# A change to a kernel

A Trainium2 kernel in raw Bass. Each change is traced through the code before it is run; then its result is given, and at the end why.

## The inputs

From the reference program:

~~~python
kernel_name = 'mk_seq_postln_d1_jaxref_r8_d2a42f'
~~~

The reference program's inputs, by name, type and shape:

~~~text
L0_attn_x: float32 [16, 256, 128]
L0_attn_Wq: float32 [128, 128]
L0_attn_Wk: float32 [32, 128]
L0_attn_Wv: float32 [32, 128]
L0_attn_Wg: float32 [32, 128]
L0_attn_Wo: float32 [128, 128]
L0_attn_q_gain: float32 [16]
L0_attn_lambda_param: float32 [16]
L0_ffn_cn_w1: float32 [128, 128]
L0_ffn_cn_b1: float32 [128]
L0_ffn_cn_w2: float32 [128, 64]
L0_ffn_cn_b2: float32 [64]
L0_ffn_cn_w3: float32 [64, 32]
L0_ffn_cn_b3: float32 [32]
L0_ffn_cn_w4: float32 [32, 1]
L0_ffn_cn_b4: float32 [1]
L0_ffn_gc_w1: float32 [128, 64]
L0_ffn_gc_b1: float32 [64]
L0_ffn_gc_w2: float32 [64, 32]
L0_ffn_gc_b2: float32 [32]
L0_ffn_gc_w3: float32 [32, 1]
L0_ffn_gc_b3: float32 [1]
L0_ffn_adaptive_range: float32 [1]
~~~

## The kernel

This version passes the check below. Parts that the changes do not touch are left out, as marked.

~~~python
import concourse.bass as bass
from concourse import mybir
from contextlib import ExitStack
F32 = mybir.dt.float32
BF16 = mybir.dt.bfloat16
I32 = mybir.dt.int32
ALU = mybir.AluOpType
ACT = mybir.ActivationFunctionType
AX = mybir.AxisListType
BATCH, SEQ, DIM = 16, 256, 128
HEADS, G, HD = 16, 4, 8
R = HEADS // G
HALF = HD // 2
T = SEQ // 128
KV = G * HD
QK = DIM + KV
PROJ = DIM + 3 * KV
SLOTS = 8
OUTROW = HALF + 1
PAD = 3 * OUTROW
VWIDTH = PAD + 32
SAFE_GAIN = 8.0
FUTURE = -1e30
CYCLES = 3
TOK = BATCH * SEQ
NEWTON = 2
ROOT_BITS = float(0x5F3759DF)
LN_EPS = 1e-5
TINY = 1e-15
RMS_EPS = 1.1920928955078125e-07
KINDS = [(0, 0), (0, 1), (1, 1)]
DIAGONAL = (0, 2)
PAIRS = G // 2
EDGE = 64
QUARTER = 32
PAST, LATE, MIDDLE = range(3)
TILES = ([(PAST, s, h) for s in range(2) for h in range(PAIRS)] + [(LATE, s, h) for s in range(2) for h in range(PAIRS)]
         + [(MIDDLE, None, None)])
TILE_BUFFER = (0, 1, 2, 0, 1, 2, 0, 1, 2)
TILE_BEFORE = (6, 7, 8, 0, 1, 2, 3, 4, 5)
MIX_PAD = OUTROW
MIX_WIDTH = MIX_PAD + 32
MIXES = 3
MIX_MIDDLE = 2
STORED_QUARTERS = ((0, 1, 2, 3), (3, 2, 1, 0))
TOKEN_QUARTERS = ((2, 1, 0, 3), (0, 1, 2, 3))
MASKS = 2 * 128 + 2 * EDGE + 128
BLOCKS = len(KINDS) * R * 2
def reach(eng, sem, n):
    if not isinstance(n, int) or n > 0:
        eng.wait_ge(sem, n)
def reach_alone(eng, sem, n, zeros_ready):
    eng.wait_ge(zeros_ready, 1)
    reach(eng, sem, n)
def block_batches(j, spread):
    c, m = divmod(j, 2)
    return [4 * c + (2 * n + m if spread else 2 * m + n) for n in range(2)]
def block_of(tile, h, j, spread):
    c, m = divmod(j, 2)
    at = h * TOK // 2 + c * 4 * SEQ
    half = tile[:, at:at + 4 * SEQ]
    if spread:
        return half.rearrange("p (a m n) -> p m a n", a=2, m=2)[:, m, :, :]
    return half.rearrange("p (m a n) -> p m a n", a=2, m=2)[:, m, :, :]
def enters_spread(u):
    return u // 2 % 2 == 1
def leaves_spread(u):
    return not enters_spread(u)
def block_kernel(nc, A, out):
    ctx = ExitStack()
    with ctx:
        def sb(name, shape, dt=F32):
            return ctx.enter_context(nc.sbuf_tensor(name, shape, dt))
        def ps(name, shape, dt=F32):
            return ctx.enter_context(nc.psum_tensor(name, shape, dt))
        def sem(name):
            return ctx.enter_context(nc.semaphore(name))
# ... lines 78 to 119 left out
        NQ = T * R * 2 * G
        NK = T * 2 * G
# ... lines 122 to 149 left out
        X = sb("X", [128, TOK])
        Y = sb("Y", [128, TOK])
# ... lines 152 to 191 left out
        S = [ps(f"S{i}", [128, 2, R * 128]) for i in range(3)]
        O = ps("O", [128, R * 128])
        M = ps("M", [128, 512])
        MB, MA, MC = S[2][:, 0, :], S[2][:, 1, :], M[:, :]
        Z_BANKS = (MB, MA, O[:, :], MC)
        BACK_BANKS = (S[1][:, 0, :], S[1][:, 1, :], S[0][:, 0, :], S[0][:, 1, :], MB, MA, O[:, :], MC)
        def back_chunk(f, t):
            bank = BACK_BANKS[0 if f == 7 and t >= 2 else f]
            return bank[:, t * 128:(t + 1) * 128]
        TURN_BANKS = (O[:, :].bitcast(BF16), S[2][:, 1, :].bitcast(BF16))
        KEY_BANK = S[2][:, 0, :].bitcast(BF16)
        MAX_BANKS = (S[1][:, 0, :], S[1][:, 1, :])
        MAX_TURN_BANKS = tuple(bank.bitcast(BF16) for bank in MAX_BANKS)
# ... lines 205 to 220 left out
        exp_done = [sem(f"exp_done_{n}") for n in range(len(TILES))]
        pv_done = [sem(f"pv_done_{m}") for m in range((len(TILES) + 1) // 2)]
        h1_done = [sem(f"h1_done{c}") for c in range(2)]
        gelu1_done = [sem(f"gelu1_done{c}") for c in range(2)]
# ... lines 225 to 243 left out
        def cycles(half_cycle):
            for u in range(2, 2 * CYCLES):
                half_cycle(u, u % 2)
        @block.sync
        def _(sp):
# ... lines 249 to 258 left out
            def load_projected(n, p):
                src = A["xT"][n + 2]
                sp.wait_ge(n_["proj_done"], n + 1)
                sp.dma_start(xT_in[p][:, :], src).then_inc(xT_loaded[p], 16)
            def load_residual(n, p):
                res = A["x"][n + 2].rearrange("(t p) d -> p t d", p=128)
                sp.wait_ge(n_["summed_done"], n + 1)
                sp.dma_start(x_res[p][:, :, :], res).then_inc(res_loaded[p], 16)
            def swap_halves(u, j):
                h = u % 2
                to, of = block_of(Y, h, j, leaves_spread(u)), block_of(X, h, j, leaves_spread(u))
                sp.wait_ge(X_done[j], u + 1)
                sp.dma_start(to[0:64], of[64:128]).then_inc(Y_loaded[h][j], 16)
                sp.dma_start(to[64:128], of[0:64]).then_inc(Y_loaded[h][j], 16)
            def swap_first(start, count):
                at = slice(start, start + 512)
                to_low, to_high, of_low, of_high = Y[0:64, at], Y[64:128, at], X0[0:64, at], X0[64:128, at]
                sp.wait_ge(n_["X0_ready"], count * 2)
                reach(sp, n_["first_Y_loaded"], (count - 1) * 32)
                sp.dma_start(to_low, of_high).then_inc(n_["first_Y_loaded"], 16)
                sp.dma_start(to_high, of_low).then_inc(n_["first_Y_loaded"], 16)
            def turn_parts(b):
                p = b % 2
                sp.wait_ge(n_["parts_ready"], b + 1)
                if b >= 2:
                    sp.wait_ge(scores_done[len(TILES) - 1], b - 1)
                sp.dma_start(qk[p][:, :, :], parts[:, :, :, :].rearrange("p u s d -> p (u s d)"), transpose=True)\
                  .then_inc(n_["qk_turned"], 16)
# ... lines 287 to 292 left out
            def load_weights(part):
                for dst, name in loads[3 * part:3 * part + 3]:
                    sp.dma_start(dst, A[name]).then_inc(n_["ffn_loaded"], 16)
# ... lines 296 to 298 left out
            for s in range(BATCH - 2):
                if s + 2 < BATCH - 2:
                    load_projected(s + 2, s % 2)
                if s >= 5 and s % 2 == 1:
                    swap_first(512 * (s // 2 - 2), s // 2 - 1)
                if s == 4:
# ... lines 305 to 328 left out
        def _(pe):
            def project(b, p, half_b):
                reach(pe, n_["qkvg_ready"], b)
                reach(pe, n_["summed_done"], b - 3)
                pe.wait_ge(xT_loaded[p], (half_b + 1) * 16)
                for t in range(T):
                    mm = pe.matmul(M[:, t * PROJ:(t + 1) * PROJ], xT_in[p][:, t * 128:(t + 1) * 128], w_proj[:, :],
                                   start=True, stop=True)
                mm.then_inc(n_["proj_done"], 1)
            def turn_queries(b, t, parts_in="parts_ready", turned="turned", banks=TURN_BANKS):
                if parts_in is not None:
                    pe.wait_ge(n_[parts_in], b + 1)
                bank = banks[t]
                for n in range(R * 2):
                    u = (t * R * 2 + n) * G
                    mm = pe.transpose(bank[:, n * 128:(n + 1) * 128],
                                      parts[:, u:u + G, :, :].rearrange("p u s d -> p (u s d)"), ident16[:, :])
                mm.then_inc(n_[f"q{t}_{turned}"], 1)
            def turn_first_keys():
                for n in range(T * 2):
                    u = NQ + n * G
                    mm = pe.transpose(KEY_BANK[:, n * 128:(n + 1) * 128],
                                      parts[:, u:u + G, :, :].rearrange("p u s d -> p (u s d)"), ident16[:, :])
                mm.then_inc(n_["k_turned"], 1)
            def keep_awake(count):
                pe.wait_ge(n_["warm_ready"], 1)
                for _ in range(count):
                    pe.matmul(S[0][:, 0, :], warm[:, 0:128], warm[:, :], start=True, stop=True)
            def operands_turned(b):
                if isinstance(b, int) and b == 0:
                    pe.wait_ge(n_["k_ready"], 2)
                    pe.wait_ge(n_["q0_ready"], 1)
                    pe.wait_ge(n_["q1_ready"], 2)
                else:
                    pe.wait_ge(n_["qk_turned"], b * 16)
            def past_operands_turned(b):
                if isinstance(b, int) and b == 0:
                    pe.wait_ge(n_["k_ready"], 1)
                    pe.wait_ge(n_["q1_ready"], 1)
                else:
                    pe.wait_ge(n_["qk_turned"], b * 16)
            def group_rows(g):
                return slice(32 * g, 32 * g + 32)
            def blocks_for_maximum(b, p):
                operands_turned(b)
                reach(pe, exp_done[7], b)
                for k, (kt, qt) in enumerate(KINDS):
                    for n in range(R * 2):
# ... lines 377 to 380 left out
                        for g in range(G):
# ... lines 382 to 385 left out
                            mm = pe.matmul(cols, qT[p][group_rows(g), qt, r, s, :], kT[p][group_rows(g), kt, s, :],
                                           start=True, stop=k not in DIAGONAL)
                            if k in DIAGONAL:
                                mm = pe.matmul(cols, ident16[:, :], future16[:, qt, :], start=False, stop=True)
# ... lines 390 to 392 left out
            def halves(t):
                return slice(EDGE * t, EDGE * t + EDGE)
            def quarters(p, rows, t, s):
                return qT[p][rows, t, :, s, :].rearrange("p r (e n) -> p e r n", e=4)
            def past_scores(p, bank, s, h):
                for j in range(2):
                    rows = group_rows(2 * h + j)
                    q = qT[p][rows, 1, :, s, :].rearrange("p r (e n) -> p r e n", e=4)[:, :, ::-1, :]
                    mm = pe.matmul(bank[:, j, :], kT[p][rows, 0, s, :], q, start=True, stop=True)
                return mm
            def late_quarter(p, n, e):
                _, s, h = TILES[n]
                for t in range(T):
                    at = t * 256 + e * 128
                    for j in range(2):
                        rows = group_rows(2 * h + j)
                        pe.matmul(S[TILE_BUFFER[n]][:, j, at:at + 128], kT[p][rows, t, s, :],
                                  quarters(p, rows, t, s)[:, 1 - e if t else 2 + e],
                                  start=e == 0 and t == 0, stop=False, skip_group_check=True)
            def first_quarter(p, n):
                _, s, h = TILES[n]
# ... lines 414 to 429 left out
            def middle_part(p, n, h):
                for s in range(2):
                    for t in range(T):
                        for j in range(2):
                            rows = group_rows(2 * h + j)
                            at = (2 * h + s) * 128
                            pe.matmul(S[TILE_BUFFER[n]][halves(t), j, at:at + 128], kT[p][rows, t, s, halves(t)],
                                      quarters(p, rows, t, s)[:, 1 + t], start=s == 0, stop=False, skip_group_check=True)
            def middle_mask(n, h):
                for j in range(2):
                    rows = halves(j)
                    quarter = ident16[rows, EDGE * j:EDGE * j + QUARTER].rearrange("p (o n) -> p o n", o=1)\
                        .broadcast_to([EDGE, 2 * R, QUARTER])
                    mm = pe.matmul(S[TILE_BUFFER[n]][:, j, h * 256:(h + 1) * 256], middle16[rows, :], quarter,
                                   start=False, stop=True, skip_group_check=True)
                return mm
            def bank_free(b, n):
                before = TILE_BEFORE[n]
                if before < n:
                    pe.wait_ge(exp_done[before], b + 1)
                else:
                    reach(pe, exp_done[before], b)
            def past_pair(b, p, n, general):
                if n == 0:
                    past_operands_turned(b)
                    if general:
                        pe.wait_ge(n_["q0_ready_max"], b + 1)
                        pe.wait_ge(n_["q1_ready_max"], b + 1)
                for m in (n, n + 1):
                    _, s, h = TILES[m]
                    if m == 2 and isinstance(b, int) and b == 0:
                        pe.wait_ge(n_["q1_ready"], 2)
                    bank_free(b, m)
                    past_scores(p, S[TILE_BUFFER[m]], s, h).then_inc(scores_done[m], 1)
            def late_pair(b, p, n):
                for m in (n, n + 1):
                    bank_free(b, m)
                for m in (n, n + 1):
                    late_quarter(p, m, 0)
                for m in (n, n + 1):
                    first_quarter(p, m)
                for m in (n, n + 1):
                    late_quarter(p, m, 1)
                for m in (n, n + 1):
                    late_mask(m)
            def middle_half(b, p, n, h):
                if h == 0:
                    bank_free(b, n)
                else:
                    pe.wait_ge(n_["middle_half_done"], b + 1)
                middle_part(p, n, h)
                middle_mask(n, h).then_inc(scores_done[n] if h == 1 else n_["middle_half_done"], 1)
            def weigh(b, p, m):
                if m == 0:
                    pe.wait_ge(n_["values_ready"], b + 1)
                    reach(pe, n_["o_turned"], b)
                if m == 2:
                    pe.wait_ge(n_["mixed_ready"], b + 1)
                for n in (2 * m, 2 * m + 1):
                    if n < len(TILES):
                        pe.wait_ge(exp_done[n], b + 1)
                s = m % 2
                if m < 2:
                    at = PAD - OUTROW * (2 + s)
                    for g in range(G):
                        mm = pe.matmul(O[32 * g:32 * g + 32, :], values[p][:, 0, g, s, at:at + 32], probs_past[:, s, g, :],
                                       start=m == 0, stop=False)
                elif m < 4:
                    for t in range(T):
                        for e in range(2):
                            to = 3 if e == 1 else 2 * t
                            for g in range(G):
                                if e == 1:
                                    at = PAD - OUTROW * (2 * t + s)
                                    weights = values[p][:, t, g, s, at:at + 32]
                                else:
                                    at = MIX_PAD - OUTROW * s
                                    weights = mixed[p][:, t, g, s, at:at + 32]
                                mm = pe.matmul(O[32 * g:32 * g + 32, :].rearrange("p (r n) -> p r n", r=R)[:, :, QUARTER * to:QUARTER * to + QUARTER],
                                               weights, probs_late[:, s, g, t * 256 + e * 128:t * 256 + e * 128 + 128],
                                               start=False, stop=False)
                else:
                    for s in range(2):
                        at = MIX_PAD - OUTROW * s
                        for g in range(G):
                            mm = pe.matmul(O[32 * g:32 * g + 32, :].rearrange("p (r n) -> p r n", r=R)[:, :, QUARTER:2 * QUARTER],
                                           mixed[p][:, MIX_MIDDLE, g, s, at:at + 32], probs_middle[:, g % 2, g // 2, s, :],
                                           start=False, stop=s == 1)
                mm.then_inc(pv_done[m], 1)
            def output_projection(b, project_more, bank=M):
                pe.wait_ge(n_["w_out_step_done"], 3)
                pe.wait_ge(n_["headsT_ready"], b + 1)
                reach(pe, n_["X0_ready"], b - 1)
                if project_more:
                    pe.wait_ge(n_["qkvg_ready"], b + 4)
                for t in range(T):
                    mm = pe.matmul(bank[:, t * 128:(t + 1) * 128], headsT[:, t * 128:(t + 1) * 128], w_out[:, :],
                                   start=True, stop=True)
                mm.then_inc(n_["projected"], 1)
            def turn_x1(b, project_more, bank=M):
                pe.wait_ge(n_["x1_ready"], b + 1)
                reach(pe, n_["summed_done"], b + 2 if not isinstance(b, int) or b < BATCH - 1 else BATCH)
                if project_more:
                    pe.wait_ge(n_["qkvg_ready"], b + 6)
                for t in range(T):
                    mm = pe.transpose(bank[:, t * 128:(t + 1) * 128], x1[:, t, :], ident[:, :])
                mm.then_inc(n_["x1_turned"], 1)
            def attend(b, p, half_b, general):
                first, last = (isinstance(b, int) and b == n for n in (0, BATCH - 1))
                project_more = not last and not (isinstance(b, int) and b == BATCH - 2)
                if last:
                    weigh(b - 1, 1 - p, 3)
                    weigh(b - 1, 1 - p, 4)
                past_pair(b, p, 0, general)
                if not first:
                    if not last:
                        weigh(b - 1, 1 - p, 3)
                        weigh(b - 1, 1 - p, 4)
                else:
                    if not general:
                        turn_queries(0, 0)
                    project(2, 0, 1)
                    pe.wait_ge(n_["k_ready"], 2)
                past_pair(b, p, 2, general)
                if project_more and not first:
                    project(b + 2, p, half_b + 1)
                if first:
                    operands_turned(0)
                weigh(b, p, 0)
                late_pair(b, p, 4)
                if not isinstance(b, int) or b >= 3:
                    turn_x1(b - 3, project_more)
                weigh(b, p, 1)
                late_pair(b, p, 6)
                weigh(b, p, 2)
                middle_half(b, p, 8, 0)
                middle_half(b, p, 8, 1)
                if not first:
                    output_projection(b - 1, project_more)
                if general and not last:
                    blocks_for_maximum(b + 1, 1 - p)
            def attention(general):
                keep_awake(4)
                pe.wait_ge(n_["ident16_ready"], 2)
                pe.wait_ge(n_["first_parts_ready"], 3)
                turn_first_keys()
                turn_queries(0, 1, None)
                if general:
                    turn_queries(0, 0)
                    blocks_for_maximum(0, 0)
                batches(pe, lambda b, p, half_b: attend(b, p, half_b, general))
            keep_awake(6)
            pe.wait_ge(n_["w_proj_loaded"], 16)
            project(0, 0, 0)
            keep_awake(2)
            project(1, 1, 0)
            pe.wait_ge(n_["bounded_ready"], 1)
            is_bounded = pe.value_load(bounded[0:1, 0:1], min_val=0, max_val=1)
            keep_awake(4)
            with pe.If(is_bounded < 1):
                attention(True)
            with pe.Else():
                attention(False)
            def dense1(u, h, first, *blocks):
                for j in blocks:
                    c = j // 2
                    if u == 0:
                        pe.wait_ge(exp_done[6 + c], BATCH)
                    elif c == 0:
                        pe.wait_ge(gelu2_done[j], u)
                    else:
                        pe.wait_ge(gelu1_done[1], u)
                    if not first:
                        pe.wait_ge(X_done[j], u - 1)
                    elif u == 1:
                        pe.wait_ge(n_["X0_ready"], (10, 12, BATCH, BATCH)[j])
                    mm = pe.matmul(S[c][:, j % 2, :], cn_w1[:, :], block_of(X0 if first else X, h, j, enters_spread(u)),
                                   start=True, stop=True)
                    if j % 2 == 1:
                        mm.then_inc(h1_done[c], 1)
            def dense2(u, c):
                pe.wait_ge(gelu1_done[c], u + 1)
                pe.wait_ge(gelu1_done[0], u + 1)
                bank = S[0][:, c, :]
                for j in range(2):
                    mm = pe.matmul(bank[64 * j:64 * j + 64, :], cn_w2[:, :], h1[:, (2 * c + j) * 512:(2 * c + j + 1) * 512],
                                   start=True, stop=True)
                mm.then_inc(h2_done[c], 1)
            def dense3(u):
                for c in range(2):
                    pe.wait_ge(gelu2_done[c], u + 1)
                for j in range(2):
                    reach(pe, tanh_done[j], u)
                for c in range(2):
                    for half in range(2):
# ... lines 625 to 656 left out
            def half_cycle(u, h):
                dense1(u, h, False, 0)
                dense3(u - 1)
                dense1(u, h, False, 1)
                spread_z(u - 1)
                dense1(u, h, False, 2, 3)
                dense2(u, 0)
                dense2(u, 1)
            def chunk(tile, f, t):
                return block_of(tile, f // 4, f % 4, True)[:, t // 2, t % 2 * 128:t % 2 * 128 + 128]
            def turn_sums(f):
                pe.wait_ge(X_done[f], 2 * CYCLES - 1)
                pe.wait_ge((gelu1_done[1], gelu1_done[1], gelu2_done[0], gelu2_done[1])[f], 2 * CYCLES)
                for t in range(4):
                    mm = pe.transpose(back_chunk(f, t), chunk(X, f, t), ident[:, :])
                mm.then_inc(n_["turned_back"], 1)
            def turn_states(f):
                pe.wait_ge(tanh_done[f - 4], 2 * CYCLES)
                if f == 7:
                    pe.wait_ge(n_["result_ready"], 1)
                for t in range(4):
                    fresh = t == 0 or f == 7 and t == 2
                    pe.matmul(back_chunk(f, t), chunk(X0, f, t), ident[:, :], start=fresh, stop=False)
                    pe.matmul(back_chunk(f, t), chunk(X, f, t), ident[:, :], start=False, stop=False)
            def turn_product(f):
                pe.wait_ge(n_["gain_diag_ready"], 1)
                pe.wait_ge(cY_done[f - 4], 2 * CYCLES)
                for t in range(4):
                    whole = t == 3 or f == 7 and t == 1
                    mm = pe.matmul(back_chunk(f, t), cY[:, f - 4, t * 128:(t + 1) * 128], gain_diag[:, :], start=False, stop=whole)
                mm.then_inc(n_["turned_back"], 1)
            last_b = BATCH - 1
            weigh(last_b, last_b % 2, 3)
            weigh(last_b, last_b % 2, 4)
            pe.wait_ge(n_["ffn_loaded"], 16 * FFN_LOADS)
            dense1(0, 0, True, 0, 1)
# ... lines 693 to 716 left out
            turn_sums(1)
            spread_z(5)
            turn_sums(2)
            turn_sums(3)
            turn_states(4)
            turn_states(5)
            for f in range(4, 8):
                turn_product(f)
                if f < 6:
                    turn_states(f + 2)
        @block.scalar
        def _(act):
            def copy_projection(b, p):
                act.wait_ge(n_["proj_done"], b + 1)
                reach(act, n_["values_ready"], b - 1)
                act.activation(qkvg[p][:, :, :].rearrange("p t c -> p (t c)"), M[:, 0:T * PROJ], ACT.Copy)\
                   .then_inc(n_["qkvg_ready"], 1)
            def keep_x1(b, bank=M):
                at = b * SEQ
                act.wait_ge(n_["x1_turned"], b + 1)
                act.activation(X0[:, bass.ds(at, SEQ)], bank[:, 0:SEQ], ACT.Copy, accum_out=xsum[:, bass.ds(b, 1)])\
                   .then_inc(n_["X0_ready"], 1)
            def gate_tanh(b, p):
                act.wait_ge(n_["qkvg_ready"], b + 1)
                act.activation(gate[p][:, :, :], qkvg[p][:, :, QK + KV:PROJ], ACT.Tanh, scale=0.5)\
                   .then_inc(n_["gate_ready"], 1)
            def square_heads(b, p):
                act.wait_ge(n_["qkvg_ready"], b + 1)
                reach(act, n_["sum_sq_done"], b)
                act.activation(square[:, :, :], qkvg[p][:, :, 0:QK], ACT.Square).then_inc(n_["square_done"], 1)
            def exponentials(b, n):
                kind, s, h = TILES[n]
                act.wait_ge(scores_done[n], b + 1)
                if n % 2 == 0:
                    reach(act, pv_done[n // 2], b)
                if kind == MIDDLE:
                    dst = probs_middle[:, :, :, :, :].rearrange("p j h s n -> p j (h s n)")
                else:
                    dst = (probs_past if kind == PAST else probs_late)[:, s, 2 * h:2 * h + 2, :]
                act.activation(dst, S[TILE_BUFFER[n]][:, :, :], ACT.Exp).then_inc(exp_done[n], 1)
            def attend(b, p, half_b):
                project_more = not isinstance(b, int) or b < BATCH - 2
                exponentials(b, 0)
                exponentials(b, 1)
                exponentials(b, 2)
                if project_more:
                    copy_projection(b + 2, p)
                    square_heads(b + 2, p)
                exponentials(b, 3)
                exponentials(b, 4)
                if not isinstance(b, int) or b >= 3:
                    keep_x1(b - 3)
                exponentials(b, 5)
                exponentials(b, 6)
                exponentials(b, 7)
                if project_more:
                    gate_tanh(b + 2, p)
                exponentials(b, 8)
            act.dma_start(gain[:, 0:HEADS], A["gain"]).then_inc(n_["gain_loaded"], 16)
            act.dma_start(trig[:, :, :, :], A["trig"]).then_inc(n_["trig_loaded"], 16)
            for b in range(2):
                copy_projection(b, b)
                square_heads(b, b)
                gate_tanh(b, b)
            act.wait_ge(n_["ident_future_loaded"], 32)
            act.activation(ident16[:, :], ident[:, :], ACT.Copy).then_inc(n_["ident16_ready"], 1)
            act.activation(masks16[:, :], future_in[:, :], ACT.Copy).then_inc(n_["ident16_ready"], 1)
            FIRST_QUERIES, FIRST_KEYS = slice(NQ // 2, NQ), slice(NQ, NQ + NK)
            def repeat_part(units, to, count, src):
                dst = parts[:, units, to:to + count, :]
                src = src[:, units, :].rearrange("p u (o d) -> p u o d", o=1)
                return act.activation(dst, src.broadcast_to([128, units.stop - units.start, count, HALF]) if count > 1 else src, ACT.Copy)
            act.wait_ge(n_["zeros_done"], 1)
            act.wait_ge(n_["roped_done"], 1)
            repeat_part(FIRST_QUERIES, 1, 2, roped)
            repeat_part(FIRST_KEYS, 4, 2, roped).then_inc(n_["first_parts_ready"], 1)
            act.wait_ge(n_["rest1_done"], 1)
            repeat_part(FIRST_QUERIES, 4, 1, rest1)
            repeat_part(FIRST_KEYS, 1, 1, rest1).then_inc(n_["first_parts_ready"], 1)
            keys_in = KEY_BANK[:, 0:T * 2 * 128].rearrange("p (t s n) -> p t s n", t=T, s=2)
            act.wait_ge(n_["k_turned"], 1)
            act.activation(kT[0][:, 0, :, :], keys_in[:, 0, :, :], ACT.Copy).then_inc(n_["k_ready"], 1)
            act.wait_ge(n_["q1_turned"], 1)
            for s in range(2):
                act.activation(qT[0][:, 1, :, s, :], TURN_BANKS[1].rearrange("p (r s n) -> p r s n", r=R, s=2)[:, :, s, :], ACT.Copy)\
                   .then_inc(n_["q1_ready"], 1)
            act.activation(kT[0][:, 1, :, :], keys_in[:, 1, :, :], ACT.Copy).then_inc(n_["k_ready"], 1)
            batches(act, attend)
            act.wait_ge(n_["ffn_loaded"], 16 * FFN_LOADS)
            act.mul(cn_b4[:, 1:2], cn_b4[:, 0:1], 0.5)
            act.mul(gc_b3[:, 1:2], gc_b3[:, 0:1], 0.5).then_inc(n_["biases_halved"], 1)
            act.wait_ge(n_["biases_halved"], 1)
            act.activation(gelu_warm[:, :], cn_b4[:, 0:1], ACT.Gelu)
            def global_net(h, layer):
                bank = O
                act.wait_ge(n_[f"g{layer}_done"], h + 1)
                if layer == 1:
                    act.activation(hg1[:, :], bank[0:64, 0:8], ACT.Gelu, bias=gc_b1[:, :], scale=1.0 / SEQ).then_inc(n_["hg1_ready"], 1)
                elif layer == 2:
                    act.activation(hg2[:, :], bank[0:32, 0:8], ACT.Gelu, bias=gc_b2[:, :]).then_inc(n_["hg2_ready"], 1)
                else:
                    act.activation(tanh_g[:, 8 * h:8 * h + 8], bank[:, 0:8], ACT.Tanh, bias=gc_b3[:, 1:2], scale=0.5)\
                       .then_inc(n_["tanh_g_ready"], 1)
            def gelu1(u, c):
                act.wait_ge(h1_done[c], u + 1)
                if u >= 1:
                    act.wait_ge(h2_done[c], u)
                act.activation(h1[:, c * 1024:(c + 1) * 1024], S[c][:, :, :].rearrange("p s n -> p (s n)"),
                               ACT.Gelu, bias=cn_b1[:, :]).then_inc(gelu1_done[c], 1)
            def coupling_tanh(u, *blocks):
                for j in blocks:
                    act.wait_ge(z_done[j], u + 1)
                    if u >= 1:
                        act.wait_ge(cY_done[j], u)
                    act.activation(coup[:, j, :], Z_BANKS[j], ACT.Tanh, bias=cn_b4[:, 1:2], scale=0.5).then_inc(tanh_done[j], 1)
            def gelu2(u, c):
                act.wait_ge(h2_done[c], u + 1)
                if u >= 1:
                    act.wait_ge(n_["h3_done"], u)
                act.activation(h2[:, c * 512:(c + 1) * 512], S[0][:, c, :], ACT.Gelu, bias=cn_b2[:, :])\
                   .then_inc(gelu2_done[c], 1)
            def gelu3(u):
                act.wait_ge(n_["h3_done"], u + 1)
                if u >= 1:
                    for done in z_done:
                        act.wait_ge(done, u)
                act.activation(h3[:, :].rearrange("p (j n) -> p j n", j=2), S[2][:, :, 0:256], ACT.Gelu, bias=cn_b3[:, :])\
                   .then_inc(n_["gelu3_done"], 1)
            def half_cycle(u, h):
                gelu3(u - 1)
                gelu1(u, 0)
                coupling_tanh(u - 1, 0, 1, 2)
                gelu1(u, 1)
                gelu2(u, 0)
                coupling_tanh(u - 1, 3)
                gelu2(u, 1)
            def store_normalized(f, chunks=range(4)):
                act.wait_ge(n_["f_shift_done"], f + 1)
                if f >= 4:
                    act.wait_ge(stored[f % 4], 32)
                for t in chunks:
                    a = act.activation(result[:, f % 4, t, :], back_chunk(f, t), ACT.Identity,
                                       bias=f_shift[:, f, t:t + 1], scale=f_rstd[:, f, t:t + 1])
                a.then_inc(n_["result_ready"], 1)
# ... lines 861 to 887 left out
        def _(dve):
# ... lines 889 to 899 left out
            def sum_squares(b):
                dve.wait_ge(n_["square_done"], b + 1)
                dve.tensor_reduce(sum_sq[:, :], square[:, :, :].rearrange("p t (h c) -> p (t h) c", c=HD), AX.X, ALU.add)\
                   .then_inc(n_["sum_sq_done"], 1)
# ... lines 904 to 917 left out
            def turn_by_angles(b, p):
                flat = lambda a: a.rearrange("p t h s d -> p t (h s d)")
                dve.wait_ge(n_["tables_ready"], 1)
                reach(dve, n_["rotated_done"], b)
                dve.tensor_tensor(flat(turned[:, :, :, :, :]), qkvg[p][:, :, 0:QK], flat(rope_cos[:, :, :, :, :]), ALU.mult)
                for t in range(T):
# ... lines 924 to 926 left out
            def add_rotated(b):
                flat = lambda a: a.rearrange("p t h s d -> p t (h s d)")
                dve.wait_ge(n_["turned_done"], b + 1)
                dve.tensor_tensor(rotated[:, :, :], flat(turned[:, :, :, :, :]), flat(turned2[:, :, :, :, :]), ALU.add)\
                   .then_inc(n_["rotated_done"], 1)
# ... lines 932 to 959 left out
            ROPE_PARTS = [(0, HEADS, t, t * R * 2 * G, R * 2) for t in range(T)] + [(HEADS, HEADS + G, t, NQ + t * 2 * G, 2) for t in range(T)]
            FIRST_UNITS, SECOND_UNITS, ALL_UNITS = (NQ // 2, NQ + NK), (0, NQ // 2), (0, NQ + NK)
            def normalize_queries(b, units=ALL_UNITS):
                dve.wait_ge(n_["rotated_done"], b + 1)
                dve.wait_ge(n_["rstd_ready"], b + 1)
                for lo, hi, t, at, n in ROPE_PARTS:
                    if units[0] <= at < units[1]:
                        last = dve.tensor_tensor(
                            roped[:, at:at + n * G, :].rearrange("p (n g) d -> p g n d", g=G),
                            rotated[:, t, lo * HD:hi * HD].rearrange("p (g n d) -> p g n d", g=G, d=HALF),
                            rstd[:, t, lo:hi, :].rearrange("p h s -> p (h s)").rearrange("p (g n o) -> p g n o", g=G, o=1)
                            .broadcast_to([128, G, n, HALF]), ALU.mult)
                last.then_inc(n_["roped_done"], 1)
            def split(b, units=ALL_UNITS):
                def slots(lo, n, a, b_, src):
                    dst = parts[:, a:b_, lo:lo + n, :]
                    src = src[:, a:b_, :].rearrange("p u (o d) -> p u o d", o=1)
                    return dst, (src.broadcast_to([128, b_ - a, n, HALF]) if n > 1 else src)
                A, N = units
                first, second = units == FIRST_UNITS, units == SECOND_UNITS
                Q, with_keys = min(N, NQ), N > NQ
                passes = b + 1 if first else b + 2
                dve.wait_ge(n_["roped_done"], passes)
                if isinstance(b, int) and b == 1:
                    dve.wait_ge(n_["q0_turned"], 1)
                elif not isinstance(b, int) or b > 1:
                    dve.wait_ge(n_["qk_turned"], (b - 1) * 16)
                dve.tensor_copy(*slots(0, 1, A, N, roped)).then_inc(n_["part0_done"], 1)
                if not first:
                    dve.tensor_copy(*slots(1, 2, A, Q, roped))
                if with_keys and not first:
                    dve.tensor_copy(*slots(4, 2, NQ, N, roped))
                dve.wait_ge(n_["part0_done"], passes)
                dve.tensor_tensor(rest1[:, A:N, :], roped[:, A:N, :], parts[:, A:N, 0, :], ALU.subtract).then_inc(n_["rest1_done"], 1)
                dve.wait_ge(n_["rest1_done"], passes)
                dve.tensor_copy(*slots(3, 1, A, N, rest1)).then_inc(n_["part1_done"], 1)
                if not first:
                    dve.tensor_copy(*slots(4, 1, A, Q, rest1))
                if with_keys and not first:
                    dve.tensor_copy(*slots(1, 1, NQ, N, rest1))
                dve.wait_ge(n_["part1_done"], passes)
                last = dve.tensor_tensor(parts[:, A:Q, 5, :], rest1[:, A:Q, :], parts[:, A:Q, 3, :], ALU.subtract)
                if with_keys:
                    last = dve.tensor_tensor(parts[:, NQ:N, 2, :], rest1[:, NQ:N, :], parts[:, NQ:N, 3, :], ALU.subtract)
                last.then_inc(n_["first_parts_ready" if first else "parts_ready"], 1)
            def keep_first_queries():
                dve.wait_ge(n_["q0_turned"], 1)
                dve.tensor_copy(qT[0][:, 0, :, :, :].rearrange("p r s n -> p (r s n)"), TURN_BANKS[0][:, :]).then_inc(n_["q0_ready"], 1)
            def gate_values(b, p):
                dve.wait_ge(n_["gate_ready"], b + 1)
                reach(dve, pv_done[3], b - 1)
                dve.scalar_tensor_tensor(out=values[p][:, :, :, :, PAD:PAD + HALF].rearrange("p t g s d -> p t (g s) d"),
                                         in0=gate[p][:, :, :].rearrange("p t (n d) -> p t n d", d=HALF), scalar=1.0,
                                         in1=qkvg[p][:, :, QK:QK + KV].rearrange("p t (n d) -> p t n d", d=HALF),
                                         op0=ALU.add, op1=ALU.mult)\
                   .then_inc(n_["values_ready"], 1)
            def copy_queries(b, p, t):
                dve.wait_ge(n_[f"q{t}_turned_max"], b + 1)
                dve.tensor_copy(qT[p][:, t, :, :, :].rearrange("p r s n -> p (r s n)"), MAX_TURN_BANKS[t][:, :])\
                   .then_inc(n_[f"q{t}_ready_max"], 1)
            def subtract_maximum(b, p):
                for k in range(len(KINDS)):
                    for n in range(R * 2):
                        dve.wait_ge(n_["block_scored"], b * BLOCKS + k * R * 2 + n + 1)
                        dve.tensor_reduce(block_max[:, k, n * G:(n + 1) * G], MAX_BANKS[n % 2].rearrange("p (g n) -> p g n", g=G),
                                          AX.X, ALU.max).then_inc(n_["block_max_done"], 1)
                dve.wait_ge(n_["block_max_done"], (b + 1) * BLOCKS)
                dve.tensor_scalar(row_max[:, 0:NQ // 2], block_max[:, 0, :], 1.0, None, ALU.mult)
                dve.tensor_tensor(row_max[:, NQ // 2:], block_max[:, 1, :], block_max[:, 2, :], ALU.max).then_inc(n_["max_step_done"], 1)
                dve.wait_ge(n_["max_step_done"], b * 6 + 1)
                dve.tensor_scalar(minus_max[:, :], row_max[:, :], -1.0, None, ALU.mult).then_inc(n_["max_step_done"], 1)
                slot = lambda d: parts[:, 0:NQ, 6, d]
                dve.wait_ge(n_["max_step_done"], b * 6 + 2)
                dve.tensor_copy(slot(0), minus_max[:, :]).then_inc(n_["max_step_done"], 1)
                dve.wait_ge(n_["max_step_done"], b * 6 + 3)
                dve.tensor_tensor(row_max[:, :], minus_max[:, :], slot(0), ALU.subtract).then_inc(n_["max_step_done"], 1)
                dve.wait_ge(n_["max_step_done"], b * 6 + 4)
                dve.tensor_copy(slot(1), row_max[:, :]).then_inc(n_["max_step_done"], 1)
                dve.wait_ge(n_["max_step_done"], b * 6 + 5)
                dve.tensor_tensor(minus_max[:, :], row_max[:, :], slot(1), ALU.subtract).then_inc(n_["max_step_done"], 1)
                dve.wait_ge(n_["max_step_done"], b * 6 + 6)
                dve.tensor_copy(slot(2), minus_max[:, :]).then_inc(n_["max_parts_ready"], 1)
                for t in range(T):
                    copy_queries(b, p, t)
                dve.memset(parts[:, 0:NQ, 6, 0:3], 0.0)
            def turn_outputs(b):
                for done in pv_done:
                    dve.wait_ge(done, b + 1)
                dve.transpose(turned_o[:, :, :].rearrange("p (e r) c -> p e r c", e=4), O[:, :].rearrange("p (r e n) -> p e r n", r=R, e=4))\
                   .then_inc(n_["o_turned"], 1)
            def normalize_heads(b):
                of_head = turned_o[:, :, 0:4 * OUTROW].rearrange("p n (w c) -> p n w c", c=OUTROW)
                dve.wait_ge(n_["o_turned"], b + 1)
                dve.reciprocal(rden[:, :, :], of_head[:, :, :, HALF]).then_inc(n_["rden_done"], 1)
                dve.wait_ge(n_["rden_done"], b + 1)
# ... lines 1055 to 1061 left out
            def turn_heads(b):
                dve.wait_ge(n_["heads_done"], b + 1)
                reach(dve, n_["projected"], b)
                dve.transpose(headsT[:, :], heads[:, :, :].rearrange("p t c -> p (t c)")).then_inc(n_["headsT_ready"], 1)
            def add_residual(b, p, half_b, bank=M):
                dve.wait_ge(n_["projected"], b + 1)
                dve.wait_ge(res_loaded[p], (half_b + 1) * 16)
                reach(dve, n_["x1_ready"], b)
                dve.tensor_tensor(summed[:, :, :].rearrange("p t d -> p (t d)"), bank[:, 0:T * 128],
                                  x_res[p][:, :, :].rearrange("p t d -> p (t d)"), ALU.add).then_inc(n_["summed_done"], 1)
            def output_moments(b):
                dve.wait_ge(n_["summed_done"], b + 1)
                for t in range(T):
                    last = dve.bn_stats(stats[:, t, :], summed[:, t, :])
                last.then_inc(n_["stats_done"], 1)
                reach_alone(dve, n_["stats_done"], b + 1, n_["zeros_ready"])
                for t in range(T):
                    last = dve.bn_aggr(moments[:, t, :], stats[:, t, :])
                last.then_inc(n_["moments_done"], 1)
            def normalize(b):
                dve.wait_ge(n_["ln_rstd_ready"], b + 1)
                reach(dve, n_["x1_turned"], b)
                for t in range(T):
                    last = dve.tensor_scalar(x1[:, t, :], summed[:, t, :], moments[:, t, 0:1], ln_rstd[:, t:t + 1],
                                             ALU.subtract, ALU.mult)
                last.then_inc(n_["x1_ready"], 1)
            def attend(b, p, half_b, general):
                first, second, last = (isinstance(b, int) and b == n for n in (0, 1, BATCH - 1))
                project_more = not last and not (isinstance(b, int) and b == BATCH - 2)
                if project_more:
                    rotate(b + 2, p)
                if not first:
                    normalize_heads(b - 1)
                    turn_heads(b - 1)
                if not first and not second:
                    normalize(b - 2)
                if not last:
                    gate_values(b + 1, 1 - p)
                    if general:
                        subtract_maximum(b + 1, 1 - p)
                if not first:
                    add_residual(b - 1, 1 - p, half_b - (1 - p))
                if project_more:
                    normalize_queries(b + 2)
                if not first:
                    output_moments(b - 1)
                turn_outputs(b)
                if project_more:
                    split(b + 2)
            def output_weights():
                dve.wait_ge(n_["w_out_loaded"], 64)
                dve.tensor_scalar(mix[:, 0:1], lam[:, :], sel_s[:, 1:2], sel_s[:, 0:1], ALU.mult, ALU.add)
                dve.tensor_scalar(mix[:, 1:2], lam[:, :], sel_s[:, 2:3], sel_s[:, 0:1], ALU.mult, ALU.add).then_inc(n_["w_out_step_done"], 1)
                dve.wait_ge(n_["w_out_step_done"], 1)
                dve.tensor_scalar(w_out[:, :], w_o1[:, :], mix[:, 0:1], None, ALU.mult).then_inc(n_["w_out_step_done"], 1)
                dve.wait_ge(n_["w_out_step_done"], 2)
                dve.scalar_tensor_tensor(out=w_out[:, :], in0=w_o0[:, :], scalar=mix[:, 1:2], in1=w_out[:, :],
                                         op0=ALU.mult, op1=ALU.add).then_inc(n_["w_out_step_done"], 1)
            def attention(general):
                sum_squares(0)
                estimate_root(0)
                turn_by_angles(0, 0)
                add_rotated(0)
                dve.wait_ge(n_["zeros_ready"], 1)
                gate_values(0, 0)
                sum_squares(1)
                turn_by_angles(1, 1)
                normalize_queries(0, FIRST_UNITS)
                split(0, FIRST_UNITS)
                normalize_queries(0, SECOND_UNITS)
                estimate_root(1)
                split(0, SECOND_UNITS)
                add_rotated(1)
                keep_first_queries()
                if general:
                    subtract_maximum(0, 0)
                normalize_queries(1)
                split(1)
                output_weights()
                batches(dve, lambda b, p, half_b: attend(b, p, half_b, general))
            dve.wait_ge(n_["bounded_ready"], 1)
            is_bounded = dve.value_load(bounded[0:1, 0:1], min_val=0, max_val=1)
            with dve.If(is_bounded < 1):
                attention(True)
            with dve.Else():
                attention(False)
            def coupling_gains():
                dve.wait_ge(n_["ffn_loaded"], 16 * FFN_LOADS)
                dve.tensor_scalar(global_gain[:, :], arange_in[:, :], 0.7, None, ALU.mult)
                dve.tensor_scalar(gain_raw[:, :], arange_in[:, :], 0.3, None, ALU.mult).then_inc(n_["gains_ready"], 1)
                dve.wait_ge(n_["gains_ready"], 1)
                dve.tensor_scalar(gain_tiny[:, :], gain_raw[:, :], gain_raw[:, :], TINY * TINY, ALU.mult, ALU.is_lt).then_inc(n_["gains_ready"], 1)
                dve.wait_ge(n_["gains_ready"], 2)
                dve.scalar_tensor_tensor(out=gain_kept[:, :], in0=gain_tiny[:, :], scalar=2 * TINY, in1=gain_raw[:, :],
# ... lines 1156 to 1161 left out
            def steady_ratio(h):
                at = slice(8 * h, 8 * h + 8)
                dve.wait_ge(n_["gains_ready"], 4)
                dve.wait_ge(n_["tanh_g_ready"], h + 1)
                dve.tensor_scalar(steady[:, at], tanh_g[:, at], global_gain[:, :], 0.1, ALU.mult, ALU.add).then_inc(n_["steady_done"], 1)
                dve.wait_ge(n_["steady_done"], h + 1)
                dve.tensor_scalar(ratio[:, at], steady[:, at], gain_inverse[:, :], None, ALU.mult).then_inc(n_["ratio_ready"], 1)
# ... lines 1169 to 1190 left out
            def add_states(j):
                block = lambda tile: block_of(tile, 0, j, leaves_spread(2 * CYCLES - 4))
                dve.wait_ge(X_done[j], 2 * CYCLES - 3)
                dve.tensor_tensor(block(X0), block(X0), block(X), ALU.add).then_inc(n_["sums_ready"], 1)
            def half_cycle(u, h):
                for j in range(4):
                    add_turned(u, h, j)
# ... lines 1198 to 1206 left out
            def store_last():
                for t in range(2):
                    last = dve.tensor_scalar(result[:, 3, t, :], back_chunk(7, t), f_mom[:, 7, t, 0:1],
                                             f_rstd[:, 7, t:t + 1], ALU.subtract, ALU.mult)
                last.then_inc(n_["last_ready"], 1)
            def shift_of(f):
                dve.wait_ge(n_["f_rstd_done"], f + 1)
                dve.scalar_tensor_tensor(out=f_shift[:, f, :], in0=f_mom[:, f, :, 0], scalar=-1.0, in1=f_rstd[:, f, :],
                                         op0=ALU.mult, op1=ALU.mult).then_inc(n_["f_shift_done"], 1)
# ... lines 1216 to 1254 left out
        def _(pool):
# ... lines 1256 to 1277 left out
            def root(count, mean, eps, shifted, sem_in, sem_mid, out_, sem_out):
                n = shifted.shape[-1]
                pool.wait_ge(sem_in, count)
                pool.tensor_tensor(shifted, mean, eps[:, 0:n], ALU.add).then_inc(sem_mid, 1)
                pool.wait_ge(sem_mid, count)
                pool.tensor_tensor(out_, shifted, minus_half[:, 0:n], ALU.pow).then_inc(sem_out, 1)
# ... lines 1284 to 1305 left out
            def mix_values(b, p):
                pool.wait_ge(n_["values_ready"], b + 1)
                reach(pool, pv_done[4], b - 1)
                for t in range(T):
                    at = MIX_PAD + 2 * OUTROW * t
# ... lines 1311 to 1315 left out
                last.then_inc(n_["mixed_ready"], 1)
            def attend(b, p, half_b):
                first, last = (isinstance(b, int) and b == n for n in (0, BATCH - 1))
                refine_more = not last and not (isinstance(b, int) and b == BATCH - 2)
                if refine_more:
                    refine(b + 3)
                if not last:
                    mix_values(b + 1, 1 - p)
                if not first:
                    root(b, moments[:, :, 1], ln_eps, var_eps[:, :], n_["moments_done"], n_["var_eps_done"],
                         ln_rstd[:, :], n_["ln_rstd_ready"])
# ... lines 1327 to 1341 left out
FFN_LOADS = 17
ORDER, TOKENS = ([128 * t + QUARTER * e + n for t in range(T) for e in quarters[t] for n in range(QUARTER)]
                 for quarters in (STORED_QUARTERS, TOKEN_QUARTERS))
def constants():
# ... lines 1346 to 1369 left out
    own = np.zeros((128, T, MIXES), np.float32)
    for mix, first in enumerate((3, 1, 2)):
        own[:, 0, mix] = place < first
        own[:, 1, mix] = place >= first
    return dict(ident=np.eye(128, dtype=np.float32), trig=np.ascontiguousarray(trig), sel_s=sel_s, turn_sign=turn_sign,
                future=masks, own=own)
def kernel(**inputs):
# ... lines 1377 to 1379 left out
    I = {k.replace("L0_attn_", "").replace("L0_ffn_", ""): np.asarray(v) for k, v in inputs.items()}
    x = I["x"]
    woT = np.transpose(I["Wo"]).reshape(G, R, 2, HALF, DIM)
    def by_head(a):
        return np.broadcast_to(a.reshape(G, R)[:, :, None, None], (G, R, 2, HALF)).reshape(128, 1)
    def both(half):
        return np.broadcast_to(woT[:, :, half:half + 1], (G, R, 2, HALF, DIM)).reshape(128, DIM)
    col = lambda a, n: np.tile(a.reshape(-1, 1), (n, 1))
    arrays = dict(
# ... lines 1389 to 1392 left out
        cn_w1=I["cn_w1"], cn_w2=I["cn_w2"], cn_w3=I["cn_w3"], cn_w4=np.broadcast_to(np.tile(I["cn_w4"].reshape(32, 1), (4, 1)), (128, 128)),
# ... lines 1394 to 1399 left out
    aps = {k: nc.dram_tensor(f"in_{k}", v.shape, mybir.dt.from_np(v.dtype), kind="ExternalInput").ap()
           for k, v in arrays.items()}
    out = nc.dram_tensor("out", (TOK, DIM), F32, kind="ExternalOutput").ap()
# ... lines 1403 to 1406 left out
~~~

## The check

Each version is built for the chip and then run in the instruction-level simulator with its race detector on. The run must end, and the outputs must be finite and agree with the reference within bounds. A version can fail by a data race, a semaphore race, a deadlock, NaN or inf, wrong values, a read of memory that it has not written, or a refusal by the build. The simulator fills memory that was never written with NaN and refuses most reads of bytes that still belong to an earlier tile.

## Change 1, to the kernel above

~~~diff
--- before.py
+++ after.py
@@ -483,7 +483,7 @@
                 if m == 0:
                     pe.wait_ge(n_["values_ready"], b + 1)
                     reach(pe, n_["o_turned"], b)
-                if m == 2:
+                if m in (2, 3):
                     pe.wait_ge(n_["mixed_ready"], b + 1)
                 for n in (2 * m, 2 * m + 1):
                     if n < len(TILES):
@@ -538,31 +538,34 @@
                 first, last = (isinstance(b, int) and b == n for n in (0, BATCH - 1))
                 project_more = not last and not (isinstance(b, int) and b == BATCH - 2)
                 if last:
-                    weigh(b - 1, 1 - p, 3)
-                    weigh(b - 1, 1 - p, 4)
+                    for m in (3, 2, 4):
+                        weigh(b - 1, 1 - p, m)
                 past_pair(b, p, 0, general)
                 if not first:
                     if not last:
                         weigh(b - 1, 1 - p, 3)
-                        weigh(b - 1, 1 - p, 4)
+                    if project_more:
+                        project(b + 2, p, half_b + 1)
                 else:
                     if not general:
                         turn_queries(0, 0)
                     project(2, 0, 1)
                     pe.wait_ge(n_["k_ready"], 2)
                 past_pair(b, p, 2, general)
-                if project_more and not first:
-                    project(b + 2, p, half_b + 1)
+                if not first and not last:
+                    weigh(b - 1, 1 - p, 2)
+                    weigh(b - 1, 1 - p, 4)
                 if first:
                     operands_turned(0)
-                weigh(b, p, 0)
                 late_pair(b, p, 4)
                 if not isinstance(b, int) or b >= 3:
                     turn_x1(b - 3, project_more)
+                weigh(b, p, 0)
+                late_pair(b, p, 6)
+                middle_half(b, p, 8, 0)
                 weigh(b, p, 1)
-                late_pair(b, p, 6)
-                weigh(b, p, 2)
-                middle_half(b, p, 8, 0)
+                if last:
+                    weigh(b, p, 2)
                 middle_half(b, p, 8, 1)
                 if not first:
                     output_projection(b - 1, project_more)
@@ -758,19 +761,20 @@
                 project_more = not isinstance(b, int) or b < BATCH - 2
                 exponentials(b, 0)
                 exponentials(b, 1)
+                if project_more:
+                    copy_projection(b + 2, p)
                 exponentials(b, 2)
                 if project_more:
-                    copy_projection(b + 2, p)
                     square_heads(b + 2, p)
                 exponentials(b, 3)
                 exponentials(b, 4)
+                exponentials(b, 5)
                 if not isinstance(b, int) or b >= 3:
                     keep_x1(b - 3)
-                exponentials(b, 5)
                 exponentials(b, 6)
-                exponentials(b, 7)
                 if project_more:
                     gate_tanh(b + 2, p)
+                exponentials(b, 7)
                 exponentials(b, 8)
             act.dma_start(gain[:, 0:HEADS], A["gain"]).then_inc(n_["gain_loaded"], 16)
             act.dma_start(trig[:, :, :, :], A["trig"]).then_inc(n_["trig_loaded"], 16)
@@ -1007,7 +1011,7 @@
                 dve.tensor_copy(qT[0][:, 0, :, :, :].rearrange("p r s n -> p (r s n)"), TURN_BANKS[0][:, :]).then_inc(n_["q0_ready"], 1)
             def gate_values(b, p):
                 dve.wait_ge(n_["gate_ready"], b + 1)
-                reach(dve, pv_done[3], b - 1)
+                reach(dve, pv_done[2], b - 1)
                 dve.scalar_tensor_tensor(out=values[p][:, :, :, :, PAD:PAD + HALF].rearrange("p t g s d -> p t (g s) d"),
                                          in0=gate[p][:, :, :].rearrange("p t (n d) -> p t n d", d=HALF), scalar=1.0,
                                          in1=qkvg[p][:, :, QK:QK + KV].rearrange("p t (n d) -> p t n d", d=HALF),
@@ -1105,9 +1109,9 @@
                     normalize_queries(b + 2)
                 if not first:
                     output_moments(b - 1)
-                turn_outputs(b)
                 if project_more:
                     split(b + 2)
+                turn_outputs(b)
             def output_weights():
                 dve.wait_ge(n_["w_out_loaded"], 64)
                 dve.tensor_scalar(mix[:, 0:1], lam[:, :], sel_s[:, 1:2], sel_s[:, 0:1], ALU.mult, ALU.add)
~~~

### Trace

1. The diff, hunk by hunk.
   - PE `weigh`: the `mixed_ready` wait now covers m = 2 and 3.
   - PE `attend`: products (O bank) for a batch run 0, 1 in their own turn and 3, 2, 4 in the next; batch 15 runs 0, 1, 2, then 3, 4 after the loop. `project(b + 2)` (M bank) moves before `past_pair(b, p, 2)`. `weigh(b, p, 0)` follows `turn_x1`, and `weigh(b, p, 1)` sits between the middle halves.
   - ACT `attend`: `copy_projection` moves before tile 2, `keep_x1` after tile 5, `gate_tanh` before tile 7.
   - DVE `gate_values`: waits on `pv_done[2]` instead of `pv_done[3]`.
   - DVE `attend`: `split(b + 2)` now precedes `turn_outputs(b)`.

2. Does every batch get each product exactly once? Batch 0: 0 and 1 in attend(0); 3, then 2 and 4, in attend(1). Batch 13: 0 and 1 in attend(13), 3, 2, 4 in attend(14), where `project_more` is false and only the projection drops out. Batch 14: 0, 1 in attend(14), then the `(3, 2, 4)` loop opening attend(15). Batch 15: 0, 1, 2 in attend(15), then the two calls after the branch. Each `pv_done[m]` reaches 16.

3. Does the order of accumulation in O matter? `start=m == 0` covers all columns of each 32-row group; every later matmul has `start=False`. The PSUM page of the Trainium skill says that a matmul without the first flag adds where the written bit is set, and product 0 sets it for all four groups. Products 1, 3, 2 add into set columns in any order. The final product is still 4. `weigh(b, p, 1)` between the middle halves writes O while those write `S[2]`, another bank, so no clear crosses over.

4. Operands of product 3, now ahead of 2. It reads `mixed[p]`, `values[p]` and `probs_late` with s = 1. `mixed_ready >= b + 1` is now awaited at m = 3, `exp_done[6]` and `exp_done[7]` are awaited, and product 0 of that batch had already awaited `values_ready`. Product 2 keeps its own waits on tiles 4 and 5. All operands are covered.

5. Is `pv_done[2]` enough for overwriting `values`? `gate_values(b + 1)` writes the buffer of batch b-1 after `pv_done[2] >= b`. Readers of that buffer are products 0 to 3 and `mix_values`. Product 2 of batch b-1 is issued after 0, 1 and 3 for all batches up to 14, and the TensorE page says MATMULs complete in program order. Product 4 reads `mixed` and not `values`. The Pool read is covered because product 3 waited for `mixed_ready`. Batch 15 has the order 2, 3, but DVE `attend` issues `gate_values` only under `if not last`, so no writer follows it. First trips: `gate_values(1)` has a target of 0, and `gate_values(2)` waits for 1, met in attend(1).

6. Probability buffers. Tile 4 waits for `pv_done[2] >= b`, tile 6 for `pv_done[3]`, tile 8 for `pv_done[4]`. On PE, all three of batch b-1 precede `late_pair(b, p, 4)`, so the values arrive before scores 4, 6, 8. Tiles 0 and 2 need products 0 and 1 of b-1, issued in attend(b-1). The odd tiles follow their even partner on ACT's FIFO. Nothing overwrites unread weights.

7. The M bank. Per turn PE issues project(b+2), turn_x1(b-3), output_projection(b-1), the same sequence as before. project waits `qkvg_ready >= b + 2` and `summed_done >= b - 1`, covering the last reader, add_residual(b-2). turn_x1 waits `qkvg_ready >= b + 3`; output_projection waits `X0_ready >= b - 2`. With b = 3: project(5) waits for summed 2, turn_x1(0) for qkvg 6, output_projection(2) for X0 1. No overlap. For b = 14 and 15 no projection is pending.

8. Does `copy_projection` before tile 2 close a cycle? ACT waits `proj_done >= b + 3` and `values_ready >= b + 1`. PE reaches project(b+2) after tiles 0, 1 and product 3 of b-1, none of which needs tile 2 of batch b. `values_ready` comes from DVE attend(b-1), whose needs lie in PE attend(b-1). At b = 0, `values_ready >= 1` comes from `gate_values(0, 0)` before the loop. `gate[p]` and `qkvg[p]` are then overwritten after that same wait, so the earlier `gate_tanh` is safe too.

9. Score banks. Tile 2 waits `exp_done[8] >= b`, tile 3 `exp_done[0] >= b + 1`; late tiles wait for 1, 2, 3, 4; the middle waits for `exp_done[5] >= b + 1`. On ACT tile 5 now comes before `keep_x1`, so `middle_half(b, p, 8, 0)` waits for less. Products 0 and 1 come after their exponentials became possible. `keep_x1(b - 3)` needs turn_x1 after late_pair 4, which is already issued.

10. O ownership and the DVE move. `weigh(b, p, 0)` waits `o_turned >= b`, from `turn_outputs(b - 1)`, which waits for all five `pv_done`. Product 4 of b-1 is issued in attend(b) after tiles 2 and 3 (for b = 15 before tile 0), before `weigh(b, p, 0)`. Could `split(b + 1)`, now ahead of `turn_outputs(b - 1)`, block? It waits `qk_turned >= b * 16`, from `turn_parts(b)`, which needs `split(b)` in DVE attend(b-2) and `scores_done[8] >= b - 1`, PE attend(b-2). Both are earlier. Reaching product 4 of b-1 needs project(b+2), hence `summed_done >= b - 1`, raised by DVE attend(b-1) before its `turn_outputs`. turn_x1 before `weigh(b, p, 0)` needs `x1_ready >= b - 2`, also from earlier in DVE attend(b-1). No ring forms.

11. Batch 0's turned queries lie in O. `operands_turned(0)` waits `q0_ready` and still stands before `late_pair` and `weigh(0, p, 0)`; DVE's copy out raises it before its loop. The general branch moves maxima through `S[1]`, with `exp_done[7]` and `q1_ready_max` still in place. `split` touches `roped`, `parts` and `rest1`, `turn_outputs` touches `turned_o` and O, so their exchange shares no bytes.

12. Pool: `mix_values(b + 1)` waits `pv_done[4] >= b`, product 4 of b-1 in PE attend(b), before anything there needs batch b+1's mix. For batch 15 it needs `pv_done[4] >= 14`, met in attend(14), so `weigh(15, p, 2)` finds `mixed_ready` 16 without a ring. The bodies of `refine`, `rotate`, `batches`, `normalize_heads` and part of the SP loop are left out; their printed callers keep their relative order. On SP, `load_projected(n, p)` waits `proj_done >= n + 1`, which now comes earlier in a turn.

13. Weighing: all additions to O stay complete, and every moved access has a wait that precedes it. The riskiest access is the overwrite of `values` under `pv_done[2]`; the `weigh(b - 1, 1 - p, 3)` issued before product 2, with in-order matmul completion, closes it. The forecast is a pass, with the unseen SP and loop lines as the remaining doubt.

Verdict before the run: it passes the check (chance of passing: 90 in 100).

### Result

The version passed the check.

## Why change 1 passed

A near version failed with a data race:

~~~text
RaceCondition: Single-core race (core 0)
READ(mixed1) without proper synchronization with prior op WRITE(mixed1) which is Pool instruction #48, but this READ is only synchronized with Pool instructions through #47.
Prior Instruction I-9004 :  PL TensorTensor wait:S[values_ready]>=2 out=[dt.float32@mixed1_set+5:[[888, 128], [37, 24], [1, 5]]] in=[dt.float32@values1_set+15:[[752, 128], [0, 3], [47, 8], [1, 5]], dt.float32@own_set:[[6, 128], [1, 3], [0, 8], [0, 5]]] op=AluOpType.mult 
[cut]
~~~

From that version to this one:

~~~diff
--- before.py
+++ after.py
@@ -484,5 +484,5 @@
                     pe.wait_ge(n_["values_ready"], b + 1)
                     reach(pe, n_["o_turned"], b)
-                if m == 2:
+                if m in (2, 3):
                     pe.wait_ge(n_["mixed_ready"], b + 1)
                 for n in (2 * m, 2 * m + 1):
~~~

The change runs product 3 of every batch but the last before product 2: `weigh(b - 1, 1 - p, 3)` follows `past_pair(b, p, 0, general)`, and 2 comes a pair later; for batch 14 the loop `for m in (3, 2, 4)` does it. Both take `mixed[p]` as weights for e = 0, and Pool writes it in `mix_values`. In the kernel before the change, `if m == 2:` sufficed: product 2 awaited `mixed_ready`, and product 3 followed on the same PE queue.

With 3 first, that protection would arrive too late. `if m in (2, 3):` makes product 3 await `mixed_ready >= b + 1` itself, and Pool raises it on the last instruction of `mix_values`.

The near version differs only in that line. Its message reports a READ of `mixed1` ordered with Pool only through #47, while #48, waiting on `values_ready` >= 2 and so belonging to batch 1, writes it. The printed part of the message does not name the reader. Product 2 awaits `mixed_ready` itself and product 4 follows product 2, so the reader is product 3, by the semaphore count that of batch 1, issued in `attend(2)`. That product's other waits, `exp_done[6]` and `exp_done[7]`, speak for ACT and do not imply that Pool's write has finished.

The rule comes from the code and the message: a read of what another engine writes needs a wait that covers its writer, before the first reader in issue order. The wait `reach(dve, pv_done[2], b - 1)` does not depend on this line: product 2 awaits `mixed_ready` itself, which covers Pool's read of `values`, and it follows product 3 in every batch whose buffer is written again.

On a chip. No chip run of this version is shown, and a pass in the simulator leaves that open.

The trace in hindsight. The forecast was right. Step 4 decided it: it noted that `mixed_ready >= b + 1` "is now awaited at m = 3", the exact line whose absence fails the near version. Step 5 rests on the same wait for the Pool read of `values`, though product 2's own wait covers that read as well. Step 13 ranked the `values` overwrite as riskiest, while the run shows the `mixed` read as the place that breaks. Step 11 is loose in placing batch 0's turned queries in O: `TURN_BANKS` puts only those of t = 0 there, and those of t = 1 lie in `S[2]`, where `q1_ready` guards them. Step 12 leans on `refine`, `batches` and part of the SP loop, which are left out, and says so; the pass settles that doubt for the simulator only.

To carry over. When consumers on one in-order queue are reordered, find which of them carried the wait for a shared operand, and check that the new first reader carries it.
